# A change to a kernel

A Trainium2 kernel in raw Bass. Each change is traced through the code before it is run; then its result is given, and at the end why.

## The inputs

From the reference program:

~~~python
kernel_name = 'mk_cond_resid_d2_seqx_r2_710a6b'
~~~

The reference program's inputs, by name, type and shape:

~~~text
x: float32 [8, 512, 512]
cond_1024: float32 [8, 512]
mask_Bx1x1xS_ff0: float32 [8, 1, 1, 512]
L0_cond_c_attn_w: float32 [512, 1536]
L0_cond_c_attn_b: float32 [1536]
L0_cond_c_proj_w: float32 [512, 512]
L0_cond_c_proj_b: float32 [512]
L0_cond_uk_w: float32 [512, 512]
L0_cond_uk_b: float32 [512]
L0_cond_uv_w: float32 [512, 512]
L0_cond_uv_b: float32 [512]
L1_cond_Wx: float32 [512, 512]
L1_cond_Wh: float32 [512, 512]
L1_cond_b: float32 [512]
~~~

## The kernel

This version passes the check below. Parts that the changes do not touch are left out, as marked.

~~~python
from contextlib import ExitStack
import concourse.bass as bass
from concourse import mybir
P = 128
Q = 32
B = 8
S = 512
D = 512
H = 16
DH = D // H
C = D // P
HC = H // C
BLOCKS = S // P
PAIRS = B // 2
TRIPS = BLOCKS * PAIRS
UNITS = 2 * H
HEADS = TRIPS * UNITS
GROUPS = HEADS // HC
STEPS = S // (BLOCKS * PAIRS)
HALF = STEPS // 2
OUTS = S // HALF
SCALE = DH ** -0.5
ROOT = DH ** 0.5
BANK = 512
PROBS = 4
TURNED = 6
TILES = 2
VTILES = 3
TURN_LAG = 4
PV_LAG = 10
F32 = mybir.dt.float32
F32R = mybir.dt.float32r
ALU = mybir.AluOpType
ACT = mybir.ActivationFunctionType
AX = mybir.AxisListType
WEIGHT_LOADS = 16 * 2
SETUP_LOADS = 16 * 11
LAGS = {
    "DVE": {"xsplit": 0.7, "q": 0.7, "k": 0.7, "v": 0.2, "imgscore": 0.2, "score": 0.2, "turn": 0.2, "imgprob": 0.0,
            "total": 0.5, "norm": 0.2, "attnlow": 0.9, "proj": 0.2, "step": 0.1, "out": 0.2},
    "ACT": {"xsplit": 0.0, "q": 0.2, "k": 0.2, "score": 0.8, "turn": 0.2, "imgprob": 0.2, "imgturn": 0.2,
            "rowturn": 0.2, "norm": 0.6, "wx": 0.2, "x1n": 0.2, "step": 0.7},
    "POOL": {"mskload": 0.0, "keep": 0.2, "vstore": 1.0, "x1n": 0.8, "finished": 0.0, "out": 1.0},
    "SP": {"xload": 0.8, "vimgload": 0.5, "q": 1.3, "k": 1.3, "kqload": 0.0, "vload": 0.5},
}
DENSE_KINDS = ("q", "k", "v", "imgscore", "imgturn", "rowturn", "proj", "wx", "x1n", "out")
def block_of(g):
    return g // PAIRS
def main_order():
    out = []
    def project(g):
        return ([("xsplit", g, k, 0.0) for k in range(2)]
                + [e for c in (0, 1) for e in (("q", g, c, 1.4), ("k", g, c, 1.4), ("imgscore", g, c, 0.5))]
                + [("v", g, i, 1.4) for i in range(4)] + [("vstore", g, 0, 0.0)]
                + [e for c in (2, 3) for e in (("q", g, c, 1.4), ("k", g, c, 1.4), ("imgscore", g, c, 0.5))])
    def finish(g):
        last = "keep" if block_of(g) == BLOCKS - 1 else "wx"
        return ([("proj", g, c, 1.4) for c in range(C)] + [("xload", g + 2, 0, 0.0)] * (g + 2 < TRIPS)
                + [("x1n", g, e, 0.85) for e in range(2)]
                + [(last, g, c, 1.7 * (last == "wx")) for c in range(C)] + [("finished", g, 0, 0.0)])
    out += [("xload", 0, 0, 0.0), ("xload", 1, 0, 0.0), ("mskload", 0, 0, 0.0), ("mskload", 0, 1, 0.0),
            ("vimgload", 0, 0, 0.0), ("vimgload", 0, 1, 0.0)] + project(0)
    side, loads = [], [("kqload", group, 0, 0.0) for group in range(TILES)]
    loads += [("vload", group, 0, 0.0) for group in range(VTILES)]
    def flush():
        ready = {(kind, g, i) for kind, g, i, _ in out[-200:]}
        for load in list(loads):
            trip, c = load[1] // 8, load[1] % C
            after = ("k", trip, c) if load[0] == "kqload" else ("vstore", trip, 0)
            if after in ready or load[1] % 8 > C:
                out.append(load)
                loads.remove(load)
    for u in range(HEADS + 2 * H):
        g, h = divmod(u, UNITS)
        if h == 0 and g < TRIPS:
            out += side
            flush()
            side = project(g + 1) if g + 1 < TRIPS else []
        if h == 10 and g:
            side = finish(g - 1) + side
        block, h2 = divmod(u, H)
        if h2 == 8 and 0 < block <= 2 * TRIPS:
            out.append(("norm", block - 1, 0, 0.9))
            if block + 1 < 2 * TRIPS:
                out.append(("vimgload", (block + 1) // 2, (block + 1) % 2, 0.0))
        if h2 == 9 and 0 < block <= 2 * TRIPS:
            out.append(("attnlow", block - 1, 0, 0.0))
        p = block_of(min(g, TRIPS - 1))
        if u >= PV_LAG and (u - PV_LAG) % HC == 0 and u - PV_LAG < HEADS:
            v = u - PV_LAG
            out.append(("pv", v // HC, 0, 0.05 + 0.213 * (block_of(v // UNITS) + 1)))
            if v // HC + VTILES < GROUPS:
                loads.append(("vload", v // HC + VTILES, 0, 0.0))
        if TURN_LAG <= u < HEADS + TURN_LAG:
            v = u - TURN_LAG
            out.append(("turn", v, 0, 0.11 * (block_of(v // UNITS) + 1)))
        if u < HEADS:
            out.append(("score", u, 0, max(0.11, 0.053 * (p + 1)) + 0.06))
            if u % HC == HC - 1 and u // HC + TILES < GROUPS:
                loads.append(("kqload", u // HC + TILES, 0, 0.0))
            if h2 == 15 and block + 2 < 2 * TRIPS:
                out.append(("mskload", (block + 2) // 2, block % 2, 0.0))
        if 0 < block <= 2 * TRIPS:
            out += {1: [("imgprob", block - 1, 0, 0.0)], 2: [("total", block - 1, 0, 0.0)],
                    4: [("imgturn", block - 1, 0, 0.15)], 5: [("rowturn", block - 1, 0, 0.45)]}.get(h2, [])
        if g < TRIPS:
            room = UNITS - 1 - h
            take = len(side) if room == 0 else -(-len(side) // (room + 1))
            if h < 10 and g:
                take = 0
            out += side[:take]
            side = side[take:]
        else:
            out += side
            side = []
        flush()
    return out
def order():
    main = main_order()
    ends = {g: n for n, (kind, g, _, _) in enumerate(main) if kind == "finished"}
    begins = {}
    for n, (kind, g, _, _) in enumerate(main):
        if kind in ("wx", "keep"):
            begins.setdefault(g, n)
    place = {}
    for group in range((BLOCKS - 1) * PAIRS):
        first, last = ends[group + PAIRS - 1] + 1, begins[group + PAIRS]
        whole = sum(w for *_, w in main[first:last])
        done, n = 0.0, 0
        for at in range(first, last):
            done += main[at][3]
            while n < STEPS and done >= whole * (n + 0.5) / STEPS:
                place.setdefault(at, []).append(group * STEPS + n)
                n += 1
        assert n == STEPS
    plan = {name: [] for name in ("PE", "DVE", "ACT", "POOL", "SP")}
    clock = 0.0
    def put(kind, g, i, w):
        nonlocal clock
        plan["PE"].append((len(plan["PE"]), kind, g, i))
        clock += w
        for name, lags in LAGS.items():
            if kind in lags:
                plan[name].append((clock + lags[kind], kind, g, i))
    def step(t):
        put("step", t, 0, 0.85)
        if t % HALF == 1 and t > HALF:
            put("out", t // HALF - 1, 0, 0.5)
    for at, (kind, g, i, w) in enumerate(main):
        put(kind, g, i, w)
        for t in place.get(at, []):
            step(t)
    put("tail", 0, 0, 4.0)
    for t in range((BLOCKS - 1) * P, S):
        step(t)
        clock += 1.2
    put("out", OUTS - 1, 0, 0.5)
    return {name: [event[1:] for event in sorted(plan[name], key=lambda event: event[0])] for name in plan}
def attention_recurrence(nc, x, cond, mask, w_qkv, b_qk, b_v, w_proj, b_proj, uk_w, uk_b, uv_w, uv_b,
                         w_x, w_h, b_h, ident_in, causal_in, headmask_in, out):
    ORDER = order()
    JOB = {}
    for kind, g, i in ORDER["PE"]:
        if kind in DENSE_KINDS:
            JOB[kind, g, i] = len(JOB)
    with ExitStack() as ctx:
        def sb(name, shape, dt=F32):
            return ctx.enter_context(nc.sbuf_tensor(name, shape, dt))
        def sem(name):
            return ctx.enter_context(nc.semaphore(name))
# ... lines 171 to 173 left out
        wproj_lo = sb("wproj_lo", [P, C, D], F32R)
        wx = sb("wx", [P, C, D])
        wh = sb("wh", [P, C, D])
        bqk = sb("bqk", [P, 2, C])
# ... lines 178 to 203 left out
        total = sb("total", [P, 2, H])
# ... lines 205 to 215 left out
        dense = [ctx.enter_context(nc.psum_tensor(f"dense{i}", [P, BANK], F32)) for i in range(2)]
        scores = [ctx.enter_context(nc.psum_tensor(f"scores{i}", [P, BANK], F32)) for i in range(2)]
        turned = [ctx.enter_context(nc.psum_tensor(f"turned{i}", [P, BANK], F32)) for i in range(2)]
        pv = ctx.enter_context(nc.psum_tensor("pv", [P, BANK], F32))
        rec = ctx.enter_context(nc.psum_tensor("rec", [P, BANK], F32))
        vnew = vbuf[:, 0:2 * D].rearrange("p (e d) -> p e d", e=2)
# ... lines 222 to 244 left out
        kq_dram = nc.dram_tensor("kq_dram", [3, PAIRS, P, C, 2, P + S], F32, kind="Internal").ap()
        v_dram = nc.dram_tensor("v_dram", [B, S, D], F32, kind="Internal").ap()
        vimg_dram = nc.dram_tensor("vimg_dram", [B, H, D], F32, kind="Internal").ap()
        x1_dram = nc.dram_tensor("x1_dram", [B, S, D], F32, kind="Internal").ap()
# ... lines 249 to 263 left out
        vimg_loaded = [sem(f"vimg_loaded{e}") for e in range(2)]
        vimg_stored = sem("vimg_stored")
        mask_scaled = sem("mask_scaled")
        mask_ready = sem("mask_ready")
        q_high = sem("q_high")
        k_high = sem("k_high")
        q_stored = [sem(f"q_stored{i}") for i in range(2)]
        k_stored = [sem(f"k_stored{i}") for i in range(2)]
        tile_loaded = [sem(f"tile_loaded{i}") for i in range(TILES)]
        v_stored = sem("v_stored")
        v_loaded = [sem(f"v_loaded{i}") for i in range(VTILES)]
        dense_ready = sem("dense_ready")
        dense_copied = [sem(f"dense_copied{i}") for i in range(2)]
        scores_ready = sem("scores_ready")
        shifted_ready = sem("shifted_ready")
        probs_ready = sem("probs_ready")
        turned_ready = sem("turned_ready")
        turned_copied = [sem(f"turned_copied{i}") for i in range(2)]
        pv_done = sem("pv_done")
# ... lines 283 to 302 left out
        def folded(ap):
            return ap.rearrange("p (j f c) -> p f j c", j=C, f=C)
        def bank(kind, g, i):
            return dense[JOB[kind, g, i] % 2]
        def copied(kind, g, i):
            return dense_copied[JOB[kind, g, i] % 2]
        def wait_bank(eng, kind, g, i):
            n = JOB[kind, g, i]
            if n > 1:
                eng.wait_ge(dense_copied[n % 2], n // 2)
        def wait_dense(eng, kind, g, i):
            eng.wait_ge(dense_ready, JOB[kind, g, i] + 1)
        def wait_copied(eng, kind, g, i):
            n = JOB[kind, g, i]
            eng.wait_ge(dense_copied[n % 2], n // 2 + 1)
        def heads_tile(group):
            n = P + P * (block_of(group // 8) + 1)
            return kq_tiles[:, group % TILES, 0:HC * n].rearrange("p (j n) -> p j n", j=HC)
        def rec_bank(t):
            return scores[0] if t >= (BLOCKS - 1) * P and t % 2 == 0 else rec
        def split_product(out, hi, lo, moving_hi, moving_lo, first, last):
            pe = nc.tensor
            pe.matmul(out, hi, moving_hi, start=first, stop=False)
            pe.matmul(out, hi, moving_lo, start=False, stop=False)
            return pe.matmul(out, lo, moving_hi, start=False, stop=last)
        def halves(e):
            return [(slice(None), slice(C // 2 * k, C // 2 * (k + 1)), slice(P * e, P * e + P)) for k in range(2)]
        block = ctx.enter_context(nc.Block())
        @block.sync
        def _(sp):
            for tile, a in ((ident[:], ident_in), (cond_sb, cond), (ukb[:], uk_b), (headmask, headmask_in),
                            (bv[:], uv_b.rearrange("(a n) -> a n", a=1).broadcast_to([P, D])),
                            (bqk[:], b_qk), (bproj[:], b_proj), (bx[:], b_h), (causal[:], causal_in),
                            (uk_raw, uk_w), (uv_raw, uv_w)):
                sp.dma_start(tile, a).then_inc(setup_loaded, 16)
            for i in range(2 * C):
                f, half = divmod(i, 2)
                sp.dma_start(raw_qkv[i], w_qkv[:, f, W2 * half:W2 * (half + 1)]).then_inc(qkv_loaded[i], 16)
            sp.wait_ge(setup_turned, 2 * C)
            for c in range(C):
                sp.dma_start(raw_proj[c], w_proj[:, c, :]).then_inc(proj_loaded, 16)
            for kind, g, i in ORDER["SP"]:
                p, r = divmod(g, PAIRS)
                if kind == "xload":
                    if g > 1:
                        wait_copied(sp, "proj", g - 2, C - 2)
                        wait_copied(sp, "proj", g - 2, C - 1)
                    for k in range(2):
                        sp.dma_start(xin[:, g % 2, 2 * k:2 * k + 2, :], x[g, :, 2 * k:2 * k + 2, :]
                                     ).then_inc(x_loaded[g % 2][k], 16)
                elif kind == "vimgload":
                    if g == 0:
                        sp.wait_ge(vimg_stored, 16)
                    else:
                        sp.wait_ge(attn_summed, 2 * (g - 1) + i + 1)
                    sp.dma_start(vimg[:, i, :], vimg_dram[2 * r + i, :, :]).then_inc(vimg_loaded[i], 16)
                elif kind in ("q", "k"):
                    wait_copied(sp, kind, g, i)
                    if kind == "q":
                        parts, at, stored = (qs_hi, qs_hi, qs_lo), 0, q_stored
                    else:
                        parts, at, stored = (ks_hi, ks_lo, ks_hi), P * (p + 1), k_stored
                    for part, src in enumerate(parts):
                        sp.dma_start(kq_dram[part, r, :, i, :, at:at + P],
                                     src[:, i % 2, :].bitcast(F32).rearrange("p (e t) -> p e t", e=2)
                                     ).then_inc(stored[i % 2], 16)
                elif kind == "kqload":
                    trip, k = divmod(g, 8)
                    p, r = divmod(trip, PAIRS)
                    e, c = divmod(k, C)
                    sp.wait_ge(q_stored[c % 2], 48 * (2 * trip + c // 2 + 1))
                    sp.wait_ge(k_stored[c % 2], 48 * (2 * trip + c // 2 + 1))
                    if g >= TILES:
                        sp.wait_ge(scores_ready, HC * (g - TILES + 1))
                    for part in range(3):
                        sp.dma_start(heads_tile(g)[Q * part:Q * part + Q].bitcast(F32),
                                     kq_dram[part, r, :, c, e, 0:P + P * (p + 1)]
                                     .rearrange("(j d) t -> d j t", d=Q)).then_inc(tile_loaded[g % TILES], 16)
                elif kind == "vload":
                    trip, k = divmod(g, 8)
                    p, r = divmod(trip, PAIRS)
                    e, c = divmod(k, C)
                    sp.wait_ge(v_stored, 32 * (trip + 1))
                    if g >= VTILES:
                        sp.wait_ge(pv_done, g - VTILES + 1)
                    sp.dma_start(vtile[g % VTILES][:, 0:p + 1, :],
                                 v_dram[2 * r + e, 0:P * (p + 1), P * c:P * c + P]
                                 .rearrange("(n q) d -> q n d", q=P)).then_inc(v_loaded[g % VTILES], 16)
        @block.gpsimd
        def _(pool):
            pool.wait_ge(image_ready, 2)
            pool.dma_start(vimg_dram.rearrange("b h d -> (b h) d"), vimg_heads).then_inc(vimg_stored, 16)
            pool.dma_start(bv[:], b_v.rearrange("(a n) -> a n", a=1).broadcast_to([P, D])).then_inc(bv_loaded, 16)
            for tile, w in ((wx, w_x), (wh, w_h)):
                pool.dma_start(tile[:], w).then_inc(weights_loaded, 16)
            pool.wait_ge(setup_loaded, SETUP_LOADS)
            def load_x1(o):
                b, at = divmod(o * HALF, P)
                pool.wait_ge(x1_stored, 32 * PAIRS * (b + 1))
                if o:
                    pool.wait_ge(out_stored, 16 * o)
                pool.dma_start(x1out[:], x1_dram[:, P * b + at:P * b + at + HALF, :]).then_inc(x1out_loaded, 16)
            for kind, g, i in ORDER["POOL"]:
                p, r = divmod(g, PAIRS)
                if kind == "mskload":
                    if g == 0:
                        pool.wait_ge(low_ready, 2 * C)
                    else:
                        pool.wait_ge(shifted_ready, UNITS * (g - 1) + H * (i + 1))
                    pool.dma_start(msk[:, i, 0:P * (p + 1)], mask[2 * r + i, 0, 0:1, 0:P * (p + 1)]
                                   .broadcast_to([P, P * (p + 1)])).then_inc(msk_loaded[i], 16)
                    pool.wait_ge(msk_loaded[i], 16 * (g + 1))
                    pool.tensor_scalar(msk[:, i, 0:P * (p + 1)], msk[:, i, 0:P * (p + 1)], ROOT, None,
                                       ALU.mult).then_inc(mask_scaled, 1)
                    pool.wait_ge(mask_scaled, 2 * g + i + 1)
                    pool.tensor_tensor(msk[:, i, P * p:P * (p + 1)], msk[:, i, P * p:P * (p + 1)],
                                       causal[:], ALU.add).then_inc(mask_ready, 1)
                elif kind == "keep":
                    wait_copied(pool, "proj", g, C - 2)
                    wait_copied(pool, "proj", g, C - 1)
                    if i == 0:
                        pool.wait_ge(pre_ready, STEPS * (g - PAIRS + 1))
                    pool.tensor_copy(x1kept[:, :, r, :, i, :, :],
                                     x1T[:, i, :].rearrange("p (e a k t) -> p a k e t", e=2, a=PAIRS, k=2)
                                     ).then_inc(x1_kept, 1)
                elif kind == "vstore":
                    for n in range(4):
                        wait_copied(pool, "v", g, n)
                    for e in range(2):
                        pool.dma_start(v_dram[2 * r + e, P * p:P * p + P, :], vnew[:, e, :]).then_inc(v_stored, 16)
                elif kind == "x1n":
                    wait_copied(pool, "x1n", g, i)
                    pool.dma_start(x1_dram[2 * r + i, P * p:P * p + P, :], x1nat[:, i, :]).then_inc(x1_stored, 16)
                elif kind == "finished" and g == PAIRS - 1:
                    load_x1(0)
                elif kind == "out":
                    wait_copied(pool, "out", g, 0)
                    pool.dma_start(out[:, g * HALF:(g + 1) * HALF, :], x1out[:]).then_inc(out_stored, 16)
                    if g + 1 < OUTS:
                        load_x1(g + 1)
            pool.wait_ge(out_stored, 16 * OUTS)
            pool.wait_ge(v_stored, 32 * TRIPS)
            pool.wait_ge(x1_stored, 32 * TRIPS)
            pool.wait_ge(vimg_stored, 16)
        @block.scalar
        def _(act):
            for i in range(2 * C):
                f, half = divmod(i, 2)
                act.wait_ge(qkv_loaded[i], 16)
                act.copy(wqkv_hi[:, f, W2 * half:W2 * (half + 1)], raw_qkv[i]).then_inc(high_ready, 1)
            act.wait_ge(setup_loaded, SETUP_LOADS)
            act.wait_ge(proj_loaded, 16 * C)
            for c in range(C):
                act.copy(wproj_hi[:, c, :], raw_proj[c]).then_inc(high_ready, 1)
            for kind, g, i in ORDER["ACT"]:
                p, r = divmod(g, PAIRS)
                if kind == "xsplit":
                    act.wait_ge(x_loaded[g % 2][i], 16 * (g // 2 + 1))
                    if g:
                        wait_dense(act, "v", g - 1, 3)
                    act.copy(xT_hi[:, 2 * i:2 * i + 2, :], xin[:, g % 2, 2 * i:2 * i + 2, :]).then_inc(xT_high, 1)
                elif kind in ("q", "k"):
                    wait_dense(act, kind, g, i)
                    n = 2 * g + i // 2
                    if kind == "q":
                        hi, t, stored, high = qs_hi, 0, q_stored, q_high
                        if g or i > 1:
                            wait_dense(act, "imgscore", *((g, i - 2) if i > 1 else (g - 1, i + 2)))
                    else:
                        hi, t, stored, high = ks_hi, 1, k_stored, k_high
                    if n:
# ... lines 474 to 505 left out
                elif kind == "wx":
                    wait_dense(act, kind, g, i)
                    if i == 0 and g >= PAIRS:
                        act.wait_ge(pre_ready, STEPS * (g - PAIRS + 1))
                    cells = xw[:, r, :, i] if p % 2 == 0 else xw[:, :, r, i]
                    act.activation(cells.rearrange("p g e t -> p g e t"),
# ... lines 512 to 524 left out
        def _(dve):
            def split_qkv(i):
                f, half = divmod(i, 2)
                part = slice(W2 * half, W2 * (half + 1))
                dve.wait_ge(high_ready, i + 1)
                dve.tensor_tensor(wqkv_lo[:, f, part], raw_qkv[i], wqkv_hi[:, f, part].bitcast(F32), ALU.subtract
                                  ).then_inc(low_ready, 1)
# ... lines 532 to 547 left out
            for j in range(HC):
                rows = slice(Q * j, Q * j + Q)
                dve.tensor_tensor(kimg[rows, :, :, j], scores[1][rows, 0:C * B].rearrange("p (c b) -> p c b", c=C),
                                  ukb[rows, :].unsqueeze(2).broadcast_to([Q, C, B]), ALU.add).then_inc(kimg_ready, 1)
            dve.wait_ge(kimg_ready, HC)
            dve.tensor_scalar(kimg[:], kimg[:], -SCALE, None, ALU.mult).then_inc(kimg_ready, 1)
# ... lines 554 to 560 left out
            dve.wait_ge(setup_product, 2)
            dve.tensor_tensor(vimg_all, turned[0][:, :], bv[:], ALU.add).then_inc(image_ready, 1)
            dve.wait_ge(image_ready, 1)
            dve.tensor_tensor(vimg_heads, vimg_all, headmask, ALU.mult).then_inc(image_ready, 1)
            for c in range(C):
                dve.wait_ge(high_ready, 2 * C + c + 1)
                dve.tensor_tensor(wproj_lo[:, c, :], raw_proj[c], wproj_hi[:, c, :].bitcast(F32), ALU.subtract
                                  ).then_inc(low_ready, 1)
            def set_out(r, half):
                dve.tensor_copy(x1step[:, half].rearrange("p f b t -> p f (b t)")
                                .rearrange("p f (g u) -> p g f u", g=PAIRS),
                                x1kept[:, r, :, half].rearrange("p g f e t -> p g f (e t)")
                                ).then_inc(x1_set_out, 1)
            for kind, g, i in ORDER["DVE"]:
                p, r = divmod(g, PAIRS)
                if kind == "xsplit":
                    half = slice(2 * i, 2 * i + 2)
                    dve.wait_ge(xT_high, 2 * g + i + 1)
                    dve.tensor_tensor(xT_lo[:, half, :], xin[:, g % 2, half, :], xT_hi[:, half, :].bitcast(F32), ALU.subtract
                                      ).then_inc(xT_low, 1)
                elif kind in ("q", "k"):
                    high, hi, lo, t = (q_high, qs_hi, qs_lo, 0) if kind == "q" else (k_high, ks_hi, ks_lo, 1)
                    dve.wait_ge(high, C * g + i + 1)
                    dve.scalar_tensor_tensor(out=lo[:, i % 2, :], in0=bank(kind, g, i)[:, 0:2 * P],
                                             scalar=bqk[:, t, i:i + 1], in1=hi[:, i % 2, :].bitcast(F32),
                                             op0=ALU.add, op1=ALU.subtract).then_inc(copied(kind, g, i), 1)
                elif kind == "v":
                    wait_dense(dve, kind, g, i)
                    if i == 0:
                        dve.wait_ge(bv_loaded, 16)
                        if g:
                            dve.wait_ge(v_stored, 32 * g)
                    e, half = divmod(i, 2)
                    cols = slice(half * D // 2, (half + 1) * D // 2)
                    dve.tensor_tensor(vnew[:, e, cols], bank(kind, g, i)[:, 0:D // 2], bv[:, cols], ALU.add
                                      ).then_inc(copied(kind, g, i), 1)
                elif kind == "imgscore":
                    wait_dense(dve, kind, g, i)
                    dve.tensor_reduce(nimg[:, g % 2, :, HC * i:HC * i + HC],
                                      bank(kind, g, i)[:, 0:4 * HC].rearrange("p (e k j) -> p e j k", e=2, k=2),
                                      AX.X, ALU.add).then_inc(copied(kind, g, i), 1)
                elif kind == "score":
                    trip, u = divmod(g, UNITS)
                    n = P * (block_of(trip) + 1)
                    e, h = divmod(u, H)
                    dve.wait_ge(scores_ready, g + 1)
                    if g >= PROBS:
                        dve.wait_ge(turned_ready, g - PROBS + 1)
                    if h == 0:
                        dve.wait_ge(mask_ready, 2 * trip + e + 1)
                        wait_copied(dve, "imgscore", trip, C - 2)
                        wait_copied(dve, "imgscore", trip, C - 1)
                    dve.tensor_tensor_reduce(out=probs[:, g % PROBS, 0:n], in0=scores[g % 2][:, 0:n],
                                             in1=msk[:, e, 0:n], scale=-SCALE, scalar=nimg[:, trip % 2, e, h:h + 1],
                                             op0=ALU.add, op1=ALU.min, accum_out=nmax[:, e, h:h + 1]
                                             ).then_inc(shifted_ready, 1)
                elif kind == "turn" and g % 2 == 0:
                    n = P * (block_of(g // UNITS) + 1)
                    dve.wait_ge(turned_ready, g + 1)
                    if g >= TURNED:
                        dve.wait_ge(pv_done, (g - TURNED) // HC + 1)
                    dve.tensor_copy(probsT[:, g % TURNED, 0:n], turned[0][:, 0:n]).then_inc(turned_copied[0], 1)
                elif kind == "imgprob":
                    e = g % 2
                    dve.wait_ge(shifted_ready, H * (g + 1))
                    dve.tensor_tensor(dimg[:, e, :], nmax[:, e, :], nimg[:, g // 2 % 2, e, :], ALU.subtract).then_inc(dimg_ready, 1)
                elif kind == "total":
                    e = g % 2
                    dve.wait_ge(pimg_ready, g + 1)
                    dve.wait_ge(probs_ready, H * (g + 1))
                    dve.tensor_tensor(total[:, e, :], rowsum[:, e, :], pimg[:, e, :], ALU.add).then_inc(total_ready, 1)
                    dve.wait_ge(total_ready, g + 1)
                    dve.reciprocal(rinv[:, e, :], total[:, e, :]).then_inc(recip_ready, 1)
                    dve.wait_ge(recip_ready, g + 1)
                    if g > 1:
# ... lines 636 to 638 left out
                    dve.tensor_copy(rinvx, rinv[:, e, :].unsqueeze(2).broadcast_to([P, H, Q])).then_inc(rinv_ready, 1)
                elif kind == "norm":
                    dve.wait_ge(attn_summed, g + 1)
                    wait_copied(dve, "rowturn", g, 0)
                    if g > 1 and g % 2 == 0:
                        trip = g // 2 - 1
                        if block_of(trip) == BLOCKS - 1:
                            wait_dense(dve, "x1n", trip, 1)
                            dve.wait_ge(x1_kept, C * (trip - (BLOCKS - 1) * PAIRS + 1))
                        else:
                            wait_dense(dve, "wx", trip, C - 1)
                    for mine in halves(g % 2):
                        chunks = mine[1]
                        dve.tensor_tensor(x1T[mine], pv[:, :].rearrange("p (c q) -> p c q", c=C)[:, chunks, :],
                                          rbc[:, chunks, :], ALU.mult).then_inc(attn_ready, 1)
                elif kind == "attnlow":
                    for k, mine in enumerate(halves(g % 2)):
                        dve.wait_ge(attn_high, 2 * g + k + 1)
                        dve.tensor_tensor(attnT_lo[mine], x1T[mine], attnT_hi[mine].bitcast(F32),
                                          ALU.subtract).then_inc(attn_split, 1)
                elif kind == "proj":
                    wait_dense(dve, kind, g, i)
                    dve.scalar_tensor_tensor(out=x1T[:, i, :], in0=bank(kind, g, i)[:, 0:2 * P],
                                             scalar=bproj[:, i:i + 1], in1=xin[:, g % 2, i, :], op0=ALU.add, op1=ALU.add
                                             ).then_inc(copied(kind, g, i), 1)
                elif kind == "step":
                    b, s = divmod(g, P)
                    r, s = divmod(s, STEPS)
                    if g == (BLOCKS - 1) * P:
                        dve.wait_ge(x1_kept, C * PAIRS)
                        dve.wait_ge(v_stored, 32 * TRIPS)
                    elif g % P == 0:
                        for c in (C - 2, C - 1):
                            wait_copied(dve, "wx", b * PAIRS + PAIRS - 1, c)
                    if b == BLOCKS - 1 and s == 0:
                        set_out(r, 0)
                    dve.wait_ge(rec_ready, g + 1)
                    dve.transpose(pre_all, rec_bank(g)[:, 0:P]).then_inc(rec_turned, 1)
                    dve.wait_ge(rec_turned, g + 1)
                    if b == BLOCKS - 1:
                        dve.tensor_tensor(pre[:, :, 0:B], pre[:, :, 0:B],
                                          bx[:].unsqueeze(2).broadcast_to([P, C, B]), ALU.add).then_inc(pre_ready, 1)
                        if s == 0:
                            set_out(r, 1)
                    else:
                        cells = xw[:, :, r, :, :, s] if b % 2 == 0 else xw[:, r, :, :, :, s]
                        sums = pre[:, :, 0:B].rearrange("p f (b e) -> p f b e", e=2)
                        dve.tensor_tensor(sums, sums, cells.rearrange("p a f e -> p f a e"), ALU.add).then_inc(pre_ready, 1)
                elif kind == "out":
                    wait_dense(dve, kind, g, 0)
                    dve.wait_ge(x1out_loaded, 16 * (g + 1))
                    dve.tensor_tensor(folded(x1out[:]),
                                      bank(kind, g, 0)[:, :].rearrange("p (f j c) -> p f j c", f=C, j=C),
                                      folded(x1out[:]), ALU.add).then_inc(copied(kind, g, 0), 1)
        @block.tensor
        def _(pe):
            pe.wait_ge(setup_loaded, SETUP_LOADS)
            for e, (raw, banks) in enumerate(((uk_raw, scores + turned), (uv_raw, dense + [pv, scores[1]]))):
                for f in range(C):
                    if (e, f) == (1, C - 1):
# ... lines 699 to 721 left out
            for kind, g, i in ORDER["PE"]:
# ... lines 723 to 753 left out
                elif kind == "score":
# ... lines 755 to 757 left out
                    if j == 0:
                        pe.wait_ge(tile_loaded[group % TILES], 48 * (group // TILES + 1))
                    if g > 1:
                        pe.wait_ge(shifted_ready, g - 1)
                    pe.matmul(scores[g % 2][:, 0:n], heads_tile(group)[0:3 * Q, j, 0:P],
                              heads_tile(group)[0:3 * Q, j, P:P + n], start=True, stop=True).then_inc(scores_ready, 1)
                elif kind == "turn":
                    p = block_of(g // UNITS)
# ... lines 766 to 771 left out
                elif kind == "pv":
                    p = block_of(g // 8)
                    c = g % C
                    for parity in range(2):
                        pe.wait_ge(turned_copied[parity], 2 * g + 2)
                    pe.wait_ge(v_loaded[g % VTILES], 16 * (g // VTILES + 1))
                    if c == 0 and g:
                        pe.wait_ge(attn_ready, 2 * (g // C))
# ... lines 780 to 795 left out
                elif kind == "norm":
                    wait_copied(pe, "imgturn", g, 0)
                    pe.wait_ge(vimg_loaded[g % 2], 16 * (g // 2 + 1))
                    for c in range(C):
# ... lines 800 to 819 left out
                elif kind == "x1n":
                    if i == 0:
                        wait_copied(pe, "proj", g, C - 2)
                        wait_copied(pe, "proj", g, C - 1)
                    for f in range(C):
                        last = pe.transpose(d[:, P * f:P * f + P], x1T[:, f, P * i:P * i + P], ident[:])
                    last.then_inc(dense_ready, 1)
                elif kind == "step":
# ... lines 828 to 830 left out
                    if tail:
                        half = g // HALF % 2
                        if g % HALF == 0:
                            pe.wait_ge(x1_set_out, g // HALF - (BLOCKS - 1) * P // HALF + 1)
                        pe.wait_ge(rec_turned, g - 1)
                        for f in range(C):
# ... lines 837 to 854 left out
def kernel(x, cond_1024, mask_Bx1x1xS_ff0, L0_cond_c_attn_w, L0_cond_c_attn_b, L0_cond_c_proj_w,
# ... lines 856 to 867 left out
    def folded(a, axis):
        axis %= a.ndim
        cut = a.reshape(a.shape[:axis] + (C, C, Q) + a.shape[axis + 1:])
        return np.swapaxes(cut, axis, axis + 1).reshape(a.shape)
    def chunked(a):
        return np.swapaxes(a.reshape((C, P) + a.shape[1:]), 0, 1)
# ... lines 874 to 889 left out
    aps = {name: nc.dram_tensor(name, a.shape, mybir.dt.from_np(a.dtype), kind="ExternalInput").ap()
           for name, a in arrays.items()}
    out = nc.dram_tensor("out", (B, S, D), F32, kind="ExternalOutput").ap()
# ... lines 893 to 895 left out
~~~

## The check

Each version is built for the chip and then run in the instruction-level simulator with its race detector on. The run must end, and the outputs must be finite and agree with the reference within bounds. A version can fail by a data race, a semaphore race, a deadlock, NaN or inf, wrong values, a read of memory that it has not written, or a refusal by the build. The simulator fills memory that was never written with NaN and refuses most reads of bytes that still belong to an earlier tile.

## Change 1, to the kernel above

~~~diff
--- before.py
+++ after.py
@@ -41,79 +41,76 @@
     "ACT": {"xsplit": 0.0, "q": 0.2, "k": 0.2, "score": 0.8, "turn": 0.2, "imgprob": 0.2, "imgturn": 0.2,
             "rowturn": 0.2, "norm": 0.6, "wx": 0.2, "x1n": 0.2, "step": 0.7},
     "POOL": {"mskload": 0.0, "keep": 0.2, "vstore": 1.0, "x1n": 0.8, "finished": 0.0, "out": 1.0},
-    "SP": {"xload": 0.8, "vimgload": 0.5, "q": 1.3, "k": 1.3, "kqload": 0.0, "vload": 0.5},
+    "SP": {"xload": 0.8, "vimgload": 0.9, "q": 1.3, "k": 1.3, "kqload": 1.4, "vload": 0.5},
 }
 DENSE_KINDS = ("q", "k", "v", "imgscore", "imgturn", "rowturn", "proj", "wx", "x1n", "out")
 def block_of(g):
     return g // PAIRS
 def main_order():
-    out = []
-    def project(g):
-        return ([("xsplit", g, k, 0.0) for k in range(2)]
-                + [e for c in (0, 1) for e in (("q", g, c, 1.4), ("k", g, c, 1.4), ("imgscore", g, c, 0.5))]
-                + [("v", g, i, 1.4) for i in range(4)] + [("vstore", g, 0, 0.0)]
-                + [e for c in (2, 3) for e in (("q", g, c, 1.4), ("k", g, c, 1.4), ("imgscore", g, c, 0.5))])
+    out, seen, loads = [], set(), [("kqload", group, 0, 0.0) for group in range(TILES)]
+    loads += [("vload", group, 0, 0.0) for group in range(VTILES)]
+    def emit(events):
+        for event in events:
+            out.append(event)
+            seen.add(event[:3])
+            for load in list(loads):
+                trip, k = divmod(load[1], 8)
+                if (("k", trip, k % C) if load[0] == "kqload" else ("vstore", trip, k // C)) in seen:
+                    out.append(load)
+                    loads.remove(load)
+    def chunk(g, c):
+        return [("q", g, c, 1.5), ("k", g, c, 1.5), ("imgscore", g, c, 0.5)]
+    def values(g, e):
+        return [("v", g, 2 * e, 1.5), ("v", g, 2 * e + 1, 1.5), ("vstore", g, e, 0.0)]
+    def begin(g):
+        return [("xsplit", g, k, 0.0) for k in range(2)]
     def finish(g):
         last = "keep" if block_of(g) == BLOCKS - 1 else "wx"
-        return ([("proj", g, c, 1.4) for c in range(C)] + [("xload", g + 2, 0, 0.0)] * (g + 2 < TRIPS)
-                + [("x1n", g, e, 0.85) for e in range(2)]
-                + [(last, g, c, 1.7 * (last == "wx")) for c in range(C)] + [("finished", g, 0, 0.0)])
-    out += [("xload", 0, 0, 0.0), ("xload", 1, 0, 0.0), ("mskload", 0, 0, 0.0), ("mskload", 0, 1, 0.0),
-            ("vimgload", 0, 0, 0.0), ("vimgload", 0, 1, 0.0)] + project(0)
-    side, loads = [], [("kqload", group, 0, 0.0) for group in range(TILES)]
-    loads += [("vload", group, 0, 0.0) for group in range(VTILES)]
-    def flush():
-        ready = {(kind, g, i) for kind, g, i, _ in out[-200:]}
-        for load in list(loads):
-            trip, c = load[1] // 8, load[1] % C
-            after = ("k", trip, c) if load[0] == "kqload" else ("vstore", trip, 0)
-            if after in ready or load[1] % 8 > C:
-                out.append(load)
-                loads.remove(load)
+        return ([("proj", g, c, 1.5) for c in range(C)] + [("xload", g + 2, 0, 0.0)] * (g + 2 < TRIPS)
+                + [("x1n", g, e, 0.55) for e in range(2)]
+                + [(last, g, c, 1.8 * (last == "wx")) for c in range(C)] + [("finished", g, 0, 0.0)])
+    emit([("xload", 0, 0, 0.0), ("xload", 1, 0, 0.0), ("mskload", 0, 0, 0.0), ("mskload", 0, 1, 0.0),
+          ("vimgload", 0, 0, 0.0), ("vimgload", 0, 1, 0.0)] + begin(0) + chunk(0, 0) + chunk(0, 1) + chunk(0, 2))
+    side, until = [], 0
     for u in range(HEADS + 2 * H):
         g, h = divmod(u, UNITS)
+        block, h2 = divmod(u, H)
         if h == 0 and g < TRIPS:
-            out += side
-            flush()
-            side = project(g + 1) if g + 1 < TRIPS else []
-        if h == 10 and g:
-            side = finish(g - 1) + side
-        block, h2 = divmod(u, H)
+            side, until = values(g, 0) + chunk(g, 3) + values(g, 1), 9
+        if h == 10:
+            side, until = [], UNITS - 1
+            if g + 1 < TRIPS:
+                side += begin(g + 1)
+            if 0 < g <= TRIPS:
+                side += finish(g - 1)
+            if g + 1 < TRIPS:
+                side += chunk(g + 1, 0) + chunk(g + 1, 1) + chunk(g + 1, 2)
         if h2 == 8 and 0 < block <= 2 * TRIPS:
-            out.append(("norm", block - 1, 0, 0.9))
+            emit([("norm", block - 1, 0, 0.9)])
             if block + 1 < 2 * TRIPS:
-                out.append(("vimgload", (block + 1) // 2, (block + 1) % 2, 0.0))
+                emit([("vimgload", (block + 1) // 2, (block + 1) % 2, 0.0)])
         if h2 == 9 and 0 < block <= 2 * TRIPS:
-            out.append(("attnlow", block - 1, 0, 0.0))
-        p = block_of(min(g, TRIPS - 1))
+            emit([("attnlow", block - 1, 0, 0.0)])
         if u >= PV_LAG and (u - PV_LAG) % HC == 0 and u - PV_LAG < HEADS:
-            v = u - PV_LAG
-            out.append(("pv", v // HC, 0, 0.05 + 0.213 * (block_of(v // UNITS) + 1)))
-            if v // HC + VTILES < GROUPS:
-                loads.append(("vload", v // HC + VTILES, 0, 0.0))
+            v = (u - PV_LAG) // HC
+            if v + VTILES < GROUPS:
+                loads.append(("vload", v + VTILES, 0, 0.0))
+            emit([("pv", v, 0, 0.1 + 0.213 * (block_of(v // 8) + 1))])
         if TURN_LAG <= u < HEADS + TURN_LAG:
             v = u - TURN_LAG
-            out.append(("turn", v, 0, 0.11 * (block_of(v // UNITS) + 1)))
+            emit([("turn", v, 0, 0.05 + 0.11 * (block_of(v // UNITS) + 1))])
         if u < HEADS:
-            out.append(("score", u, 0, max(0.11, 0.053 * (p + 1)) + 0.06))
             if u % HC == HC - 1 and u // HC + TILES < GROUPS:
                 loads.append(("kqload", u // HC + TILES, 0, 0.0))
+            emit([("score", u, 0, max(0.11, 0.053 * (block_of(g) + 1)) + 0.1)])
             if h2 == 15 and block + 2 < 2 * TRIPS:
-                out.append(("mskload", (block + 2) // 2, block % 2, 0.0))
+                emit([("mskload", (block + 2) // 2, block % 2, 0.0)])
         if 0 < block <= 2 * TRIPS:
-            out += {1: [("imgprob", block - 1, 0, 0.0)], 2: [("total", block - 1, 0, 0.0)],
-                    4: [("imgturn", block - 1, 0, 0.15)], 5: [("rowturn", block - 1, 0, 0.45)]}.get(h2, [])
-        if g < TRIPS:
-            room = UNITS - 1 - h
-            take = len(side) if room == 0 else -(-len(side) // (room + 1))
-            if h < 10 and g:
-                take = 0
-            out += side[:take]
-            side = side[take:]
-        else:
-            out += side
-            side = []
-        flush()
+            emit({1: [("imgprob", block - 1, 0, 0.0)], 2: [("total", block - 1, 0, 0.0)],
+                  4: [("imgturn", block - 1, 0, 0.15)], 5: [("rowturn", block - 1, 0, 0.5)]}.get(h2, []))
+        take = len(side) if g >= TRIPS or h >= until else -(-len(side) // (until + 1 - h))
+        emit(side[:take])
+        side = side[take:]
     return out
 def order():
     main = main_order()
@@ -123,16 +120,17 @@
         if kind in ("wx", "keep"):
             begins.setdefault(g, n)
     place = {}
-    for group in range((BLOCKS - 1) * PAIRS):
-        first, last = ends[group + PAIRS - 1] + 1, begins[group + PAIRS]
+    for b in range(BLOCKS - 1):
+        first, last = ends[(b + 1) * PAIRS - 1] + 1, begins[(b + 2) * PAIRS - 1]
         whole = sum(w for *_, w in main[first:last])
         done, n = 0.0, 0
         for at in range(first, last):
             done += main[at][3]
-            while n < STEPS and done >= whole * (n + 0.5) / STEPS:
-                place.setdefault(at, []).append(group * STEPS + n)
+            while n < P and (done >= whole * (n + 0.5) / P
+                             or at + 1 == begins.get((b + 1) * PAIRS + n // STEPS)):
+                place.setdefault(at, []).append(b * P + n)
                 n += 1
-        assert n == STEPS
+        assert n == P
     plan = {name: [] for name in ("PE", "DVE", "ACT", "POOL", "SP")}
     clock = 0.0
     def put(kind, g, i, w):
@@ -143,7 +141,7 @@
             if kind in lags:
                 plan[name].append((clock + lags[kind], kind, g, i))
     def step(t):
-        put("step", t, 0, 0.85)
+        put("step", t, 0, 1.05)
         if t % HALF == 1 and t > HALF:
             put("out", t // HALF - 1, 0, 0.5)
     for at, (kind, g, i, w) in enumerate(main):
@@ -382,7 +380,7 @@
                     trip, k = divmod(g, 8)
                     p, r = divmod(trip, PAIRS)
                     e, c = divmod(k, C)
-                    sp.wait_ge(v_stored, 32 * (trip + 1))
+                    sp.wait_ge(v_stored, 32 * trip + 16 * (e + 1))
                     if g >= VTILES:
                         sp.wait_ge(pv_done, g - VTILES + 1)
                     sp.dma_start(vtile[g % VTILES][:, 0:p + 1, :],
@@ -426,10 +424,9 @@
                                      x1T[:, i, :].rearrange("p (e a k t) -> p a k e t", e=2, a=PAIRS, k=2)
                                      ).then_inc(x1_kept, 1)
                 elif kind == "vstore":
-                    for n in range(4):
-                        wait_copied(pool, "v", g, n)
-                    for e in range(2):
-                        pool.dma_start(v_dram[2 * r + e, P * p:P * p + P, :], vnew[:, e, :]).then_inc(v_stored, 16)
+                    for n in range(2):
+                        wait_copied(pool, "v", g, 2 * i + n)
+                    pool.dma_start(v_dram[2 * r + i, P * p:P * p + P, :], vnew[:, i, :]).then_inc(v_stored, 16)
                 elif kind == "x1n":
                     wait_copied(pool, "x1n", g, i)
                     pool.dma_start(x1_dram[2 * r + i, P * p:P * p + P, :], x1nat[:, i, :]).then_inc(x1_stored, 16)
@@ -608,8 +605,8 @@
                         dve.wait_ge(turned_ready, g - PROBS + 1)
                     if h == 0:
                         dve.wait_ge(mask_ready, 2 * trip + e + 1)
-                        wait_copied(dve, "imgscore", trip, C - 2)
-                        wait_copied(dve, "imgscore", trip, C - 1)
+                    if h % HC == 0:
+                        wait_copied(dve, "imgscore", trip, h // HC)
                     dve.tensor_tensor_reduce(out=probs[:, g % PROBS, 0:n], in0=scores[g % 2][:, 0:n],
                                              in1=msk[:, e, 0:n], scale=-SCALE, scalar=nimg[:, trip % 2, e, h:h + 1],
                                              op0=ALU.add, op1=ALU.min, accum_out=nmax[:, e, h:h + 1]
~~~

### Trace

1. The diff, hunk by hunk.
 - `LAGS["SP"]`: vimgload 0.5→0.9, kqload 0.0→1.4. This moves events only in the SP queue.
 - `main_order`: rewritten around `emit`, `chunk`, `values`, `begin` and `finish`. It reorders all five queues, and `vstore` now has i = 0 or 1.
 - `order()`: steps are placed per block of P instead of per group of STEPS.
 - `step` weight 0.85→1.05.
 - SP `vload`: waits `v_stored` at 32·trip+16·(e+1), formerly 32·(trip+1).
 - POOL `vstore`: one DMA per event, after two `v` copies.
 - DVE `score`: `imgscore` waits are spread over h = 0, 4, 8, 12.

2. SP lag. Can a `kqload` stand in SP before the `q` and `k` stores that it waits for? `emit` appends the load right after `("k", trip, c)`, so its clock is no smaller. Its lag of 1.4 exceeds the 1.3 of `k`, and `q` is earlier still. The stores come first in SP, so no self-block arises there.

3. The early part of `main_order`. The prologue emits `begin(0)` and chunks 0 to 2. At u=0, `side = values(0,0)+chunk(0,3)+values(0,1)`, nine events, one per unit for h = 0 to 8. So v(0,0) falls at h=0, vstore(0,0) at h=2, k(0,3) at h=4, imgscore(0,3) at h=5 and vstore(0,1) at h=8. Group 0's pv falls at u=10, after both stores. Heads 12 to 15 need `imgscore` 3 on DVE at h=12, and PE emits it at h=5. The moved waits `wait_copied(dve, "imgscore", trip, h // HC)` therefore name jobs that stand earlier. That place closes.

4. Tile loads. Group 3 is appended to `loads` at u=7 and k(0,3) is seen at h=4, so the load follows the score at u=7. Its wait `scores_ready >= HC*(3-2+1) = 8` counts scores 0 to 7. For a `vload`, the append stands just before `emit([("pv", v, ...)])`, so the load lands behind the pv that it waits on. Both queues keep a sound order here.

5. The handover at h == 10. The lines are `side += begin(g + 1)`, then `side += finish(g - 1)`, then the three chunks of g+1. For g=0 the list is xsplit(1,0), xsplit(1,1) and the chunks; `finish` is skipped. The prologue emitted `("xload", 1, 0, 0.0)`, so trip 1's input arrives.

6. For g=1 (u=42) the list is xsplit(2,0), xsplit(2,1), proj(0,0) to proj(0,3), xload(2), x1n(0,0), x1n(0,1), wx(0,0) to wx(0,3), finished(0) and nine chunk events. That is 2+12+9 = 23 events. With `until` = 31, `take` at h=10 is ceil(23/22) = 2, so both xsplits go out at h=10 and proj(0,0) at h=11. Does anything else load trip 2's input? The prologue loads 0 and 1 only. The sole other source is `[("xload", g + 2, 0, 0.0)] * (g + 2 < TRIPS)` inside `finish`, which for `finish(0)` is xload(2), placed after the four projs.

7. Trip 2 on the engines.
 - ACT xsplit(2,0): `act.wait_ge(x_loaded[g % 2][i], 16 * (g // 2 + 1))` gives x_loaded[0][0] ≥ 32. xload(0) supplied 16; the other 16 come from xload(2).
 - SP xload(2): `wait_copied(sp, "proj", g - 2, C - 2)` and `C - 1`, hence the DVE copies of proj(0,2) and proj(0,3).
 - DVE xsplit(2,0): `dve.wait_ge(xT_high, 2 * g + i + 1)` gives xT_high ≥ 5. Trips 0 and 1 supply 4; the fifth comes from ACT's xsplit(2,0).

8. Could DVE's queue hold proj(0,2) ahead of xsplit(2,0)? `plan` is sorted by clock + lag. If xsplit has clock T, its DVE key is T+0.7. proj(0,0) adds 1.5 to the clock and has lag 0.2, so its key is at least T+1.7; proj(0,2) is at least T+4.7. DVE therefore meets xsplit(2,0) first. The Trainium skill's VectorE and ScalarE pages describe strict FIFO queues, and a wait in a queue's code holds what follows it. The cycle is DVE xsplit(2,0) → ACT xsplit(2,0) → SP xload(2) → DVE proj(0,2) and proj(0,3), which stand behind DVE xsplit(2,0). Nothing outside it increments x_loaded[0][0]. It is closed on every schedule.

9. Do the omitted lines matter to this? The `proj` branch of PE is left out, but the copied increment of proj is `.then_inc(copied(kind, g, i), 1)` in the printed DVE branch, and no printed line copies proj elsewhere. The old code had `side = finish(g - 1) + side`, with take = 0 below h = 10, so proj and xload(2) preceded xsplit(2).

10. `v_stored`. vload(0) waits for 16, and vstore(0,0) and vstore(0,1) each add 16. Does a line make the second store wait for the first to complete? POOL waits only for `wait_copied(pool, "v", g, 2 * i + n)`. DVE waits on `v_stored` only at i == 0, for 32·g. The printed lines show no such wait. The Trainium skill's DMA page says that two DMAs in flight on one semaphore can let a partial count pass, because the engines finish independently. So a count of 16 may mix increments of both stores. This is a real semaphore-race exposure from trip 0, though v(0,2) comes several microseconds later in the planned order, after chunk 3.

11. The DRAM and SBUF effects of the store split. Store i reads only `vnew[:, i, :]`, and its two waits cover v jobs 2i and 2i+1, which write those columns. No coverage is lost there.

12. Step placement. `n` advances on weight, or is forced at `begins.get((b + 1) * PAIRS + n // STEPS)`, so a slice's steps precede the `wx` or `keep` that overwrites its cells. This adds no finding.

13. Weighing. Two faults stand. The shared-count wait of step 10 is earlier in the program, but it depends on the detector treating two stores on one queue as unordered. The cycle of steps 6 to 8 needs no particular timing: once trip 1 reaches h=10, DVE, ACT and SP hold each other and the run cannot end. The forecast is a deadlock, with a semaphore race on `v_stored` as the main alternative.

Verdict before the run: it deadlocks (chance of passing: 2 in 100).

### Result

The version failed with a semaphore race.

~~~text
SemaphoreRace: Pool (I-1884) increments semaphore 139:v_stored from 16 to 32 and is not ordered after SP (I-119)'s wait for it >= 16, which can be met by Pool (I-1881) (incremented it to 16) and also by this update: on hardware the wait may pass after either.
~~~

## Trying a fix

Step 10 found it: SP's wait for 16 on `v_stored` can count Pool I-1884, the second store, beside I-1881. Pool must await the first store before the second; this also leaves every other `v_stored` count alone. The patch mends the cycle of steps 6 to 8 too.

~~~diff
--- before.py
+++ after.py
@@ -80,10 +80,8 @@
         if h == 10:
             side, until = [], UNITS - 1
-            if g + 1 < TRIPS:
-                side += begin(g + 1)
             if 0 < g <= TRIPS:
                 side += finish(g - 1)
             if g + 1 < TRIPS:
-                side += chunk(g + 1, 0) + chunk(g + 1, 1) + chunk(g + 1, 2)
+                side += begin(g + 1) + chunk(g + 1, 0) + chunk(g + 1, 1) + chunk(g + 1, 2)
         if h2 == 8 and 0 < block <= 2 * TRIPS:
             emit([("norm", block - 1, 0, 0.9)])
@@ -427,4 +425,6 @@
                     for n in range(2):
                         wait_copied(pool, "v", g, 2 * i + n)
+                    if i:
+                        pool.wait_ge(v_stored, 32 * g + 16)
                     pool.dma_start(v_dram[2 * r + i, P * p:P * p + P, :], vnew[:, i, :]).then_inc(v_stored, 16)
                 elif kind == "x1n":
~~~

The second store's increment now follows those that SP's wait for 32·trip+16 counts, and DVE's wait for 32·g already orders the next trip's first store. With `finish(g - 1)` first, proj and xload(g+1) precede xsplit(g+1), so the queue cycle opens; the 23 events still end by h = 31, and `wx` stays ahead of the norm at h = 24. The remaining risk is a wait in left-out lines that the new order of steps or loads breaks. Chance of passing: 77 in 100.

The patched version passed the check.

The run confirms that the patched version passes; it was not run on a chip. Both hunks went in together, so neither is proven alone, nor is the predicted deadlock, which no run showed. The wait cures the race. It gives up the overlap of a trip's two stores and holds Pool's queue until the first lands; one semaphore per half would leave them free. The swap puts `begin(g + 1)` later, behind all of `finish(g - 1)`.

## Why change 1 failed

For a wait for at least a count, an increment that it did not count is safe if it is ordered after the wait or after the increments that the wait counted. Before the change, `32 * (trip + 1)` needed both stores of the trip, so neither could stand in for the other.

A chip can be harmed. Pool DMAs use all 16 engines, each adding 1, and the Trainium skill's DMA page reports on trn2 that two DMAs in flight on one semaphore let a wait pass early, with stale data read. SP could then load `v_dram` rows that the first store has not landed. On this kernel that is not run.

The trace in hindsight. Step 10 found the cause; step 13 ranked it second, saying that it "depends on the detector treating two stores on one queue as unordered". The test is whether the second increment is ordered after SP's wait or after the increment that the wait counted, and Pool's `wait_copied(pool, "v", g, 2 * i + n)` has no printed tie to either. Step 3 already put vstore(0,1) at h = 8 and the first `pv` at u = 10, so no use of the loaded tile could hold the store back. Trip 0 meets this; the cycle of steps 6 to 8 begins only at u = 42.

Step 10 also says that DVE waits on `v_stored` only at i == 0; the `step` branch waits for `32 * TRIPS` too. It changes nothing here. For the strict FIFO queues that step 8 relies on, the TensorE and PSUM pages are the ones to name; the order it argues from is right.

The cycle recounts correctly (23 events, two taken at h = 10) and stands on the printed lines, but no run reached it as a failure. The patched version lacks it: all of `finish(g - 1)`, with the four proj and the xload, goes out ahead of `begin(g + 1)`.

To carry over. When one wait on a DMA semaphore is lowered to a partial count so that a load can start earlier, check that every later increment of that semaphore is ordered after the wait or after the increments that it counts. Rank such a race by where the run meets it, ahead of a deadlock several trips on.
